# A change to a kernel

A Trainium2 kernel in raw Bass. Each change is traced through the code before it is run; then its result is given, and at the end why.

## The inputs

From the reference program:

~~~python
kernel_name = 'mk_seq_postln_d2_jaxref_r8_9afc93'
~~~

The reference program's inputs, by name, type and shape:

~~~text
L0_attn_hidden_states: float32 [4, 512, 256]
L0_attn_w_qkv: float32 [256, 768]
L0_attn_b_qkv: float32 [768]
L0_attn_w_out: float32 [256, 256]
L0_attn_b_out: float32 [256]
L0_ffn_amp_w: float32 [256, 256]
L0_ffn_amp_b: float32 [256]
L0_ffn_ph_w: float32 [256, 256]
L0_ffn_ph_b: float32 [256]
L0_ffn_ent_w: float32 [2, 256, 1024]
L0_ffn_ent_b: float32 [2, 1024]
L0_ffn_ent_pw: float32 [2, 1024, 256]
L0_ffn_ent_pb: float32 [2, 256]
L0_ffn_path_w: float32 [2, 2, 256, 256]
L0_ffn_path_b: float32 [2, 2, 256]
L0_ffn_phase: float32 [2, 2, 256]
L0_ffn_ln3_g: float32 [2, 256]
L0_ffn_ln3_b: float32 [2, 256]
L0_ffn_ln4_g: float32 [2, 256]
L0_ffn_ln4_b: float32 [2, 256]
L1_attn_cos: float32 [512, 16]
L1_attn_sin: float32 [512, 16]
L1_attn_Wq: float32 [256, 256]
L1_attn_Wk: float32 [256, 256]
L1_attn_Wv: float32 [256, 256]
L1_attn_Wo: float32 [256, 256]
L1_ffn_W1: float32 [6, 1024, 256]
L1_ffn_B1: float32 [6, 1024]
L1_ffn_W2: float32 [6, 256, 1024]
L1_ffn_B2: float32 [6, 256]
L1_ffn_LN_G: float32 [5, 256]
L1_ffn_LN_B: float32 [5, 256]
~~~

## The kernel

This version passes the check below. Parts that the changes do not touch are left out, as marked.

~~~python
from contextlib import ExitStack
import numpy as np
import concourse.bass as bass
from concourse import mybir
ALU = mybir.AluOpType
ACT = mybir.ActivationFunctionType
F32 = mybir.dt.float32
F32R = mybir.dt.float32r
I32 = mybir.dt.int32
P = 128
B, S, D = 4, 512, 256
RT = S // P
KC = D // P
NT = B * RT
H, DH = 16, 16
PAIRS = H // 2
SLOT = 64
STAGES = 4
M0 = 1024
MC0 = M0 // P
BLOCKS = 6
HID = 1024
FC = HID // P
EPS = 1e-5
MASKED = -1e30
ROUND_MAGIC = 1.5 * 2.0 ** 23
TWO_PI = (6.28125, float(np.float32(2 * np.pi - 6.28125)),
          float(2 * np.pi - 6.28125 - np.float64(np.float32(2 * np.pi - 6.28125))))
PI_F32 = float(np.float32(np.pi))
G_COL = 4 + 2 * MC0 + BLOCKS * FC
B_COL = G_COL + (BLOCKS - 1) * KC
SG_COL = B_COL + (BLOCKS - 1) * KC
# ... lines 33 to 39 stand in the diff
    def step(self, instruction):
        instruction.then_inc(self.sem, 1)
        self.n += 1
    def settle(self):
        self.eng.wait_ge(self.sem, self.n)
def bcast(ap, axis, shape):
    return ap.unsqueeze(axis).broadcast_to(shape)
RSQRT_MAGIC = 0x5F1FFFF9
STEP_2 = (0.703952253, 2.38924456)
STEP_3 = 0.375
VAR_FACTOR = 1.0 / (STEP_2[0] * STEP_3) ** 2
def rstd_steps(v, chain, w, tiles, y):
    stats, mv, var, t = w["stats"], w["mv"], w["var"], w["t"]
    for k in range(len(tiles)):
        ins = v.bn_stats(stats[:, k, :], tiles[k])
    chain.step(ins)
    yield
    chain.settle()
    for k in range(len(tiles)):
        ins = v.bn_aggr(mv[:, k, :], stats[:, k, :])
    chain.step(ins)
    yield
    chain.settle()
# ... lines 63 to 116 left out
def layernorm(*args):
    for _ in layernorm_steps(*args):
        pass
class Shared:
    pass
def sb(stack, nc, name, shape, dt=F32):
    return stack.enter_context(nc.sbuf_tensor(name, shape, dt))
def place(stack, nc, name, columns):
    sb(stack, nc, name, [P, columns])
    return nc.sbuf_base - 4 * columns
def put(nc, name, offset, column, shape, dt=F32, partitions=P):
    return nc.alloc_sbuf_tensor_at(name, [partitions, *shape], dt, offset=offset + 4 * column).ap()
def sems(stack, nc, names, of=""):
    return {n: stack.enter_context(nc.semaphore(of + n)) for n in names.split()}
def build(nc, A, out):
    g = Shared()
    top = ExitStack()
    with top:
        g.ps = top.enter_context(nc.psum_tensor("ps", [P, 8, 512], F32))
        g.lnw = {"stats": sb(top, nc, "ln_stats", [P, RT, 6]), "mv": sb(top, nc, "ln_mv", [P, RT, 2]),
                 "var": sb(top, nc, "ln_var", [P, RT]), "y": sb(top, nc, "ln_y", [P, RT]),
                 "t": sb(top, nc, "ln_t", [P, RT])}
        g.factors = sb(top, nc, "norm_factors", [P, 2, 2, RT])
# ... lines 140 to 146 stand in the diff
        g.xT_l = sb(top, nc, "xT_l", [P, B, KC, S], F32R)
        g.xn = sb(top, nc, "xn", [P, 2, RT, D])
        g.hs = sb(top, nc, "hs", [P, 2, RT, D])
        g.rsum = sb(top, nc, "rsum", [P, RT, D])
        g.x_a = sb(top, nc, "x_a", [P, NT, D])
# ... lines 152 to 164 stand in the diff
        g.mlp_b2 = put(nc, "mlp_b2", heads_T, second_half + 2 * (BLOCKS - 1) * D, [BLOCKS, D])
        g.x3_dram = nc.dram_tensor("x3_kept", (B, S, D), F32, kind="Internal").ap()
        g.wave = sems(top, nc, "a_trig v_h a_hh v_gated g_zero v_c p_lin v_mv g_scale g_chain a_norm p_T a_th v_tl a_l1 v_l1 v_chain "
                      "v_scale", "wave_")
        g.second = sems(top, nc, "blocks_in g_ones p_unit a_exp a_v v_unit p_kv v_bd p_num v_att v_z p_attT a_atth v_attl "
# ... lines 170 to 193 stand in the diff
WORK_AT = ((0, 0, "stack", (1, 0)), (0, 1, "x_T", 0), (0, 2, "stack", (1, 1)),
           (1, 0, "stack", (1, 2)), (1, 1, "x_T", 1), (1, 3, "stack", (1, 3)),
           (2, 0, "att_T", 0), (2, 1, "project", (2, 0)), (2, 2, "att_T", 1),
           (3, 0, "out", 0), (3, 1, "project", (2, 1)), (3, 3, "out", 1),
           (4, 0, "stack", (2, 0)), (4, 1, "project", (2, 2)), (4, 2, "stack", (2, 1)),
           (5, 0, "project", (2, 3)), (5, 1, "stack", (2, 2)), (5, 3, "stack", (2, 3)),
           (6, 0, "project", (3, 0)), (6, 1, "project", (3, 1)), (6, 2, "next_T", 0),
           (7, 0, "project", (3, 2)), (7, 1, "next_T", 1), (7, 3, "project", (3, 3)))
HIGH_AT = {(0, 0): (1, 1), (0, 2): (1, 2), (1, 1): (1, 3), (3, 2): (2, 0), (4, 0): (2, 1), (4, 3): (2, 2),
           (5, 2): (2, 3), (7, 2): (3, 0)}
LOW_AT = {(0, 1): (1, 1), (0, 3): (1, 2), (1, 2): (1, 3), (3, 3): (2, 0), (4, 1): (2, 1), (5, 0): (2, 2),
          (5, 3): (2, 3), (7, 3): (3, 0)}
FIRST_AT = ((2, 0, "bias", 0),)
LAST_AT = ((3, 1, "entangle", (0, 0)), (4, 0, "entangle", (0, 1)), (4, 1, "constant", 0),
           (4, 2, "entangle", (1, 0)), (5, 0, "entangle", (1, 1)), (5, 1, "constant", 1),
           (5, 3, "offset", 1), (6, 0, "offset", 3), (6, 1, "offset", 2))
MATRIX_AT = {1: 0, 0: 1, 3: 2, 2: 3}
MATRIX_NUMBER = {1: 1, 3: 2, 0: 3, 2: 4}
VALUES_AT = {(0, 3): ((1, 0), (1, 1)), (1, 0): ((1, 2),), (1, 1): ((1, 3),),
             (4, 3): ((2, 0), (2, 1)), (5, 0): ((2, 2),), (5, 2): ((2, 3),)}
PREVIOUS = ("att_T", "out", "next_T")
LOW_FIRST = ((0, 2), (2, 1))
BIAS_TILE_AT = ((5, 1), (5, 2), (5, 3), (6, 0))
# ... lines 217 to 236 left out
def exchange_list(when):
    table, uses = work_table(when), []
    for p in range(PAIRS):
        for r in range(RT):
            kind, arg = table.get((p, r), (None, None))
            if r == 1 and (p < PAIRS - 1 or when != "last"):
# ... lines 243 to 250 left out
        self.before, self.after = before, after
# ... lines 252 to 263 left out
def attention0(nc, A, g, top):
    ps, ident, ident_r, xn = g.ps, g.ident, g.ident_r, g.xn
    x_in, x_res = g.hs[:, 0, :, :], g.hs[:, 1, :, :]
    GROUPS = H // 4
    UH = H // 2
    UC = 3 * D // 2
    UP = UH // 2
    COLS = [S - P * i for i in range(RT)]
    OFF = [sum(COLS[:i]) for i in range(RT)]
    s = g.first = sems(top, nc, "ident_in rope_in const_in first_T first_p first_v first_s first_copied qkv_in0 qkv_in1 out_in wsplit_h wsplit_l g_wout const_v mask_v x_in xres_in g_res g_ones "
             "p_work work_read p_ex ex_read a_xT a_attT a_nT v_xT g_rope g_chain g_val a_stack stack_low "
             "p_max v_max v_neg m_row0 m_row1 p_score a_exp g_sel p_out a_out v_chain v_norm g_x1 "
             "phase_in v_turn a_sin v_mod mod_out mod_in small_in wave_rows_in path_in gate_in ent_in l1_in last_in "
             "v_bias v_matrix a_split v_split a_gate_h v_gate_l p_gate a_gate p_tail v_tail a_c")
    wqkv_h = put(nc, "wqkv_h", g.early, 0, [KC, 3 * D], F32R)
    wqkv_l = put(nc, "wqkv_l", g.early, 6 * D, [KC, 3 * D], F32R)
    x_h = put(nc, "x_h", g.early, 12 * D, [KC, S], F32R)
    x_l = put(nc, "x_l", g.early, 16 * D, [KC, S], F32R)
    raw_path = put(nc, "raw_path", g.early, 0, [4, KC, D])
    raw_gate = put(nc, "raw_gate", g.early, 8 * D, [KC, 2 * D])
    raw_pw1 = put(nc, "raw_pw1", g.early, 12 * D, [MC0, D])
    val = put(nc, "val", g.vals, 0, [RT, H, 2 * DH])
    att_h = put(nc, "att_h", g.vals, 8 * D, [KC, S], F32R)
    att_l = put(nc, "att_l", g.vals, 12 * D, [KC, S], F32R)
# ... lines 288 to 316 stand in the diff
               spare[:, UH * SLOT:2 * UH * SLOT].rearrange("p (h n) -> p h n", n=SLOT)))
    first_banks = ((0, 1), (2, 3), (4, 5), (2, 3))
    flat = probs[:, :, :, :].rearrange("p a b c -> p (a b c)")
    raw_qkv = flat[:, 0:KC * 3 * D].rearrange("p (c n) -> p c n", c=KC)
    raw_out = flat[:, KC * 3 * D:KC * 4 * D].rearrange("p (c n) -> p c n", c=KC)
    x_dram = A["L0_attn_hidden_states"].rearrange("b (t p) d -> p b t d", p=P)
    work, outputs, exchange = ps[:, 5, :], ps[:, 6, :], ps[:, 7, :]
    block = g.block = top.enter_context(nc.Block())
    def tile_number(i, half, t):
        return RT * (2 * i + half) + t
    def entries(eng, entry):
        entry(0, "first")
        for i in range(1, B - 1):
            entry(i, "loop")
        entry(B - 1, "last")
    def score_bank(r, o):
        return 2 + (2 * r + o) % 3
    def row_gain(st, c):
        at = SG_COL + (st - 1) * KC + c
        return g.bias_col[:, at:at + 1]
    HEADS_DONE = WORK.number(B - 2, "loop", ("project", (3, RT - 1))) if B > 2 else 0
    def wait(eng, sem, count):
        if not isinstance(count, int) or count > 0:
            eng.wait_ge(sem, count)
    @block.sync
    def _(sp):
        sp.dma_start(x_in, x_dram[:, 0, :, :]).then_inc(s["x_in"], 16)
        sp.dma_start(ident[:, :], A["c_ident"]).then_inc(s["ident_in"], 16)
        sp.dma_start(wave_phase[:, 0, :], A["L0_ffn_phase"].rearrange("l w d -> (l w d)")
                     .rearrange("(p k) -> p k", p=P)).then_inc(s["phase_in"], 16)
        sp.dma_start(rope[:, :, :, :], A["c_rope"]).then_inc(s["rope_in"], 16)
        sp.dma_start(b_qkv[:, :], A["L0_attn_b_qkv"].unsqueeze(0).broadcast_to([P, 3 * D])
                     ).then_inc(s["rope_in"], 16)
        sp.dma_start(raw_out, A["L0_attn_w_out"].rearrange("(c p) n -> p c n", p=P)).then_inc(s["out_in"], 16)
        sp.dma_start(q_mask[:, :], A["c_qmask"]).then_inc(s["const_in"], 16)
        sp.dma_start(b_out[:, :], A["L0_attn_b_out"].unsqueeze(0).broadcast_to([P, D])
# ... lines 353 to 358 left out
        for name, at, n in (("L0_ffn_amp_b", 0, 2), ("L0_ffn_ph_b", 2, 2)):
            sp.dma_start(bias_rows[at:at + n, :],
                         A[name].rearrange("(c p) -> c p", p=P)).then_inc(s["small_in"], 16)
        for name, at, n in (("L0_ffn_ent_b", 4, 2 * MC0), ("L1_ffn_B1", 20, BLOCKS * FC),
                            ("L1_ffn_LN_G", G_COL, (BLOCKS - 1) * KC), ("L1_ffn_LN_B", B_COL, (BLOCKS - 1) * KC)):
            sp.dma_start(bias_rows[at:at + n, :],
                         A[name].rearrange("l (c p) -> (l c) p", p=P)).then_inc(s["small_in"], 16)
        for st in range(STAGES - 1):
            name = ("L0_ffn_ln3", "L0_ffn_ln4")[st % 2]
            for which, at in (("_g", SG_COL), ("_b", SB_COL)):
                sp.dma_start(bias_rows[at + st * KC:at + (st + 1) * KC, :],
                             A[name + which][st // 2].rearrange("(c p) -> c p", p=P)).then_inc(s["small_in"], 16)
        sp.wait_ge(s["v_mod"], 1)
        sp.dma_start(mod_dram.rearrange("(p k) -> p k", p=P), wave_phase[:, 1, :]).then_inc(s["mod_out"], 16)
# ... lines 373 to 378 left out
        sp.dma_start(g.last_b, A["L0_ffn_ln4_b"][1:2, :].broadcast_to([P, D])).then_inc(s["last_in"], 16)
        def max_row(i, when, pair):
            sp.wait_ge(s["ex_read"], EXCHANGE.number(i, when, ("neg", pair)) + 1)
            p = pair % PAIRS
            for o in range(2):
                row = o * SLOT + 3 * DH
                sp.dma_start(heads_T[row:row + 1, p // UP, 0, p % UP, :].bitcast(F32).rearrange("o (t c) -> o t c", t=RT),
                             neg_rows[o * RT:(o + 1) * RT, p % 2, :].bitcast(F32)
                             ).then_inc(s[f"m_row{p % 2}"], 16)
        def entry(i, when):
# ... lines 389 to 391 left out
            for p in range(PAIRS):
                if p < PAIRS - 1 or when != "last":
# ... lines 394 to 397 left out
                if p == 5 and when == "last":
                    sp.wait_ge(s["p_work"], WORK.number(i, when, ("entangle", (0, 1))))
                    for n, name in enumerate(("L1_attn_Wq", "L1_attn_Wk", "L1_attn_Wv", "L1_attn_Wo")):
# ... lines 401 to 405 left out
    def _(pool):
        pool.memset(val[:, :, :, DH:2 * DH], 1.0).then_inc(s["g_ones"], 1)
        pool.wait_ge(s["rope_in"], 32)
        chain = Chain(pool, s["g_chain"])
        def heads_of(t):
            return qkv[:, t, :].rearrange("p (h c d) -> p h c d", h=UH, c=3)
        def rotate(i, when, half, t):
# ... lines 413 to 419 left out
            by_cos = turned[:, 0, :].rearrange("p (h c d) -> p h c d", h=UH, c=2)
            by_sin = turned[:, 1, :].rearrange("p (h c d) -> p h c d", h=UH, c=2)
            def table(w, lo, hi):
                return rope[:, w, t, lo:hi].unsqueeze(1).unsqueeze(1).broadcast_to([P, UH, 2, hi - lo])
# ... lines 424 to 428 left out
        def values(half, t):
            u = half % 2
            pool.tensor_copy(val[:, t, u * UH:(u + 1) * UH, 0:DH], heads_of(t)[:, :, 2, :]
                             ).then_inc(s["g_val"], 1)
        def select(i, p, r):
            pool.wait_ge(s["a_exp"], 2 * ((i * PAIRS + p) * RT + r + 1))
            diagonal = probs[:, p % 2, :, OFF[J_ORDER[r]]:OFF[J_ORDER[r]] + P]
            pool.affine_select(diagonal, diagonal, [[0, 2], [1, P]], ALU.is_ge, 0.0, base=0,
                               channel_multiplier=-1).then_inc(s["g_sel"], 1)
        def stack_low(i, half, t):
            pool.wait_ge(s["a_stack"], tile_number(i, half, t) + 1)
            heads = qkv[:, t, :].rearrange("p (h c d) -> p h c d", h=UH, c=3)
            pool.tensor_tensor(q_stack[:, :, DH:2 * DH], heads[:, :, 0, :],
                            q_stack[:, :, 0:DH].bitcast(F32), ALU.subtract)
            pool.tensor_tensor(k_stack[:, :, 2 * DH:3 * DH], heads[:, :, 1, :],
                            k_stack[:, :, 0:DH].bitcast(F32), ALU.subtract).then_inc(s["stack_low"], 1)
        def keep(b, t, last=False):
# ... lines 446 to 451 left out
            ins = pool.tensor_tensor(g.x_a[:, b * RT + t, :], xn[:, 0, t, :], g.last_b, ALU.add)
            if t == RT - 1:
                ins.then_inc(s["g_x1"], 1)
        def residual_bias(b, t):
            if t == 0:
                pool.wait_ge(s["xres_in"], 16 * b + 16)
            ins = pool.tensor_tensor(x_res[:, t, :], x_res[:, t, :], b_out[:, :], ALU.add)
            if t == RT - 1:
                ins.then_inc(s["g_res"], 1)
        def entry(i, when):
            table = work_table(when)
            for p in range(PAIRS):
# ... lines 464 to 482 left out
        for t in range(RT):
            if t == 2:
                pool.wait_ge(s["wsplit_h"], 3)
                pool.tensor_tensor(wout_l[:, :, :], raw_out, wout_h[:, :, :].bitcast(F32),
# ... lines 487 to 496 left out
    def _(act):
# ... lines 498 to 513 left out
        def stack_high(i, half, t, pair=stacks[0]):
            q_s, k_s = pair
            act.wait_ge(s["g_rope"], tile_number(i, half, t) + 1)
            heads = qkv[:, t, :].rearrange("p (h c d) -> p h c d", h=UH, c=3)
            act.activation(q_s.rearrange("p h (n d) -> p h n d", d=DH)[:, :, 0:3:2, :],
                           bcast(heads[:, :, 0, :], 2, [P, UH, 2, DH]), ACT.Copy)
            act.activation(k_s.rearrange("p h (n d) -> p h n d", d=DH)[:, :, 0:2, :],
                           bcast(heads[:, :, 1, :], 2, [P, UH, 2, DH]), ACT.Copy).then_inc(s["a_stack"], 1)
        def copy_k(i, when, half, t):
            u = half % 2
            act.wait_ge(s["p_work"], WORK.number(i, when, ("stack", (half, t))))
            act.activation(heads_T[:, u, 1, :, t * P:(t + 1) * P],
                           work.rearrange("p (b c) -> p b c", c=P), ACT.Copy).then_inc(s["work_read"], 1)
        def copy_q(i, when, half, t):
            u = half % 2
            act.wait_ge(s["p_ex"], EXCHANGE.number(i, when, ("stack", (half, t))))
            act.activation(heads_T[:, u, 0, :, t * P:(t + 1) * P],
                           exchange.rearrange("p (b c) -> p b c", c=P), ACT.Copy).then_inc(s["ex_read"], 1)
        def exponentials(i, p, r):
            j = J_ORDER[r]
            for o in range(2):
                act.wait_ge(s["p_score"], ((i * PAIRS + p) * RT + r) * 2 + o + 1)
                act.activation(probs[:, p % 2, o, OFF[j]:OFF[j] + COLS[j]],
                               ps[:, score_bank(r, o), 0:COLS[j]], ACT.Exp).then_inc(s["a_exp"], 1)
        def matrix_high(st):
            src = raw_path[:, MATRIX_AT[st], :, :]
            act.wait_ge(s["v_matrix"], MATRIX_NUMBER[st])
            if st == 0:
                ins = act.activation(g.stage_w_h[:, st, :, :], src, ACT.Copy)
            else:
                for c in range(KC):
                    ins = act.activation(g.stage_w_h[:, st, c, :], src[:, c, :], ACT.Copy, scale=row_gain(st, c))
# ... lines 546 to 552 left out
        raw_loads = [(raw_gate[:, :, n * D:(n + 1) * D], A[name].rearrange("(c p) n -> p c n", p=P), "gate_in")
                     for n, name in enumerate(("L0_ffn_amp_w", "L0_ffn_ph_w"))]
# ... lines 555 to 559 left out
        def copy_outputs(i, when, q, use):
            act.wait_ge(s["p_out"], i * GROUPS + q + 1)
            act.wait_ge(s["p_ex"], EXCHANGE.number(i, when, use))
            act.activation(out_T[:, :], outputs, ACT.Copy).then_inc(s["a_out"], 1)
        def entry(i, when):
            table = work_table(when)
            for p in range(PAIRS):
# ... lines 567 to 586 left out
        def first_copies(t):
            act.wait_ge(s["first_s"], t + 1)
            for n, bank in zip((1, 0), first_banks[t]):
                act.activation(heads_T[:, 0, n, :, t * P:(t + 1) * P], ps[:, bank, :].rearrange("p (b c) -> p b c", c=P),
# ... lines 591 to 597 left out
        act.activation(wave_phase[:, 2, :], wave_phase[:, 1, :], ACT.Sin, scale=0.5).then_inc(s["a_sin"], 1)
        act.activation(wave_phase[:, 3, :], wave_phase[:, 1, :], ACT.Sin).then_inc(s["a_sin"], 1)
# ... lines 600 to 607 left out
        act.activation(wout_h[:, :, :], raw_out, ACT.Copy).then_inc(s["wsplit_h"], 1)
        first_copies(RT - 1)
        stack_high(-1, 3, 0)
        act.activation(wave_phase[:, 2, 0:1], wave_phase[:, 3, 0:1], ACT.Exp)
# ... lines 612 to 619 left out
        act.wait_ge(s["v_split"], STAGES)
# ... lines 621 to 624 left out
        for n in range(2):
            ins = act.activation(g.stage_c_hl[:, n:STAGES:2, :], g.stage_c[:, 1 - n:STAGES:2, :], ACT.Copy)
# ... lines 627 to 633 left out
    def _(pe):
        pe.wait_ge(s["ident_in"], 16)
        def max_pass(i, p, t, unit_at):
# ... lines 637 to 643 left out
            for o in range(2):
                n = (i * PAIRS + p) * 2 * RT + 2 * t + o
                rows = slice(o * SLOT, (o + 1) * SLOT)
                pe.wait_ge(s["v_max"], n + 1)
                pe.matmul(ps[:, o, 0:(t + 1) * P], heads_T[rows, p // UP, 0, p % UP, t * P:(t + 1) * P],
                          heads_T[rows, p // UP, 1, p % UP, 0:(t + 1) * P], start=True, stop=True).then_inc(s["p_max"], 1)
        def score_pass(i, p, r):
            j = J_ORDER[r]
            if r == 0:
                pe.wait_ge(s[f"m_row{p % 2}"], 32 * (i * (PAIRS // 2) + p // 2 + 1))
            wait(pe, s["a_exp"], ((i * PAIRS + p) * RT + r) * 2 - (0 if r == 0 else 1))
            for o in range(2):
                rows = slice(o * SLOT, (o + 1) * SLOT)
                pe.matmul(ps[:, score_bank(r, o), 0:COLS[j]], heads_T[rows, p // UP, 1, p % UP, j * P:(j + 1) * P],
                          heads_T[rows, p // UP, 0, p % UP, j * P:S], start=True, stop=True).then_inc(s["p_score"], 1)
        def value_pass(i, q, r):
# ... lines 660 to 664 left out
            pe.wait_ge(s["g_sel"], (i * PAIRS + 2 * q + 1) * RT + r + 1)
            for h in range(4):
                rows = 2 * DH * h
                mm = pe.matmul(outputs[rows:rows + 2 * DH, j * P:S], val[:, j, 4 * q + h, :],
                               probs[:, h // 2, h % 2, OFF[j]:OFF[j] + COLS[j]],
# ... lines 670 to 672 left out
        def max_rows(i, when, p, pair):
            pe.wait_ge(s["v_neg"], pair + 3)
            pe.wait_ge(s["ex_read"], EXCHANGE.number(i, when, ("neg", p)))
            pe.transpose(exchange[:, 0:P].bitcast(F32R), neg_max[:, :], ident_r[:, :]).then_inc(s["p_ex"], 1)
        def transpose_outputs(i, when, q):
            pe.wait_ge(s["a_out"], i * GROUPS + q + 2)
            pe.wait_ge(s["ex_read"], EXCHANGE.number(i, when, ("group", q if when != "after" else -1)))
            for t in range(RT):
                mm = pe.transpose(exchange[:, t * P:(t + 1) * P], out_T[:, t * P:(t + 1) * P], ident[:, :])
# ... lines 682 to 690 left out
        def turn_stack(bank, heads):
            for p in range(UP):
                mm = pe.transpose(bank[:, p * P:(p + 1) * P].bitcast(F32R),
                                  heads[:, 2 * p:2 * p + 2, :].rearrange("p a b -> p (a b)"), ident_r[:, :])
            return mm
        def project_out(bank, half):
            for t in (2 * half, 2 * half + 1):
                n = 0
                for c in range(KC):
                    for x, w in ((att_h, wout_h), (att_h, wout_l), (att_l, wout_h)):
# ... lines 701 to 704 left out
        def use_work(i, when, kind, arg):
# ... lines 706 to 711 left out
            elif kind == "stack":
                pe.wait_ge(s["stack_low"], tile_number(i, *arg) + 1)
                mm = turn_stack(work, k_stack)
            elif kind == "out":
                mm = project_out(work, arg)
            elif kind == "bias":
                pe.wait_ge(s["small_in"], 96 + 16 * 2 * (STAGES - 1))
                mm = pe.transpose(work[:, 0:BIAS_COLS], bias_rows[:, :], ident[0:BIAS_COLS, 0:BIAS_COLS])
# ... lines 720 to 739 left out
                                   raw_path[:, MATRIX_AT[arg], c, :], start=(c == 0), stop=(c == KC - 1))
            else:
                if kind == "x_T":
                    pe.wait_ge(s["x_in"], 16 * (i + 2))
                    src = x_in
                elif kind == "att_T":
                    pe.wait_ge(s["ex_read"], EXCHANGE.number(i, when, ("group", -1)) + 1)
                    src = att
                else:
                    pe.wait_ge(s["v_norm"], i + 1)
                    src = xn[:, 0, :, :]
                for t in range(RT):
                    mm = pe.transpose(work[:, t * P:(t + 1) * P], src[:, t, arg * P:(arg + 1) * P], ident[:, :])
            mm.then_inc(s["p_work"], 1)
            if kind == "stack":
                pe.wait_ge(s["ex_read"], EXCHANGE.number(i, when, (kind, arg)))
                mm = turn_stack(exchange, q_stack)
                mm.then_inc(s["p_ex"], 1)
        def keep_busy(bank, count):
            for _ in range(count):
                pe.matmul(bank, wout_h[:, 0, 0:P], wout_h[:, :, :].rearrange("p c d -> p (c d)"), start=True, stop=True)
        def entry(i, when):
# ... lines 762 to 773 stand in the diff
                        value_pass(i, p // 2 - 1, r + 2)
                    elif p == 0 and r < 2 and when != "first":
                        value_pass(i - 1, GROUPS - 1, r + 2)
                    row_next = r == 1 and (p < PAIRS - 1 or when != "last")
                    if row_next and p != 1:
                        max_rows(i, when, p + 1, i * PAIRS + p + 1)
                    if (p, r) in table:
                        use_work(i, when, *table[p, r])
                    if row_next and p == 1:
                        max_rows(i, when, p + 1, i * PAIRS + p + 1)
                    if group_at(p, r, when):
                        transpose_outputs(i, when, p // 2 - 1)
                    if (p, r) in KEEP_AT[when]:
                        count, use = KEEP_AT[when][p, r]
                        wait(pe, s["work_read"], WORK.number(i, when, use))
                        keep_busy(work, count)
        def first_project(half, t, bank):
            project(ps[:, bank, :], half, t).then_inc(s["first_p"], 1)
        def first_stack(t):
            pe.wait_ge(s["stack_low"], t + 1)
            for bank, heads in zip(first_banks[t], stacks[t % 2][::-1]):
                mm = turn_stack(ps[:, bank, :], heads)
            mm.then_inc(s["first_s"], 1)
# ... lines 797 to 824 left out
        for t in range(RT):
# ... lines 826 to 830 left out
            if t == 2:
                score_pass(0, 0, 0)
# ... lines 833 to 843 left out
        pe.wait_ge(s["a_exp"], 2 * B * PAIRS * RT)
# ... lines 845 to 851 left out
        turn_tail(att, 0)
# ... lines 853 to 856 left out
        for half in range(2):
# ... lines 858 to 865 left out
    def _(v):
# ... lines 867 to 871 left out
        v.memset(neg_max[:, :].bitcast(F32), 0.0)
        for pair in stacks:
            for heads in pair:
                ins = v.memset(heads[:, :, 3 * DH:SLOT].bitcast(F32), 0.0)
        chain.step(ins)
        chain.settle()
        for _, heads in stacks:
            ins = v.memset(heads[:, :, 3 * DH:3 * DH + 1].bitcast(F32), 1.0)
# ... lines 880 to 883 left out
        phase, turn, sin_half, sin_full = (wave_phase[:, n, :] for n in range(4))
# ... lines 885 to 888 left out
        before = phase
# ... lines 890 to 894 left out
        def maximum(i, p, t):
            if t == 0:
                v.wait_ge(s["v_neg"], i * PAIRS + p + 1)
            for o in range(2):
                v.wait_ge(s["p_max"], (i * PAIRS + p) * 2 * RT + 2 * t + o + 1)
                v.tensor_tensor_reduce(
                    ps[:, o, 0:(t + 1) * P], ps[:, o, 0:(t + 1) * P], q_mask[:, S - (t + 1) * P:S],
                    1.0, MASKED, ALU.add, ALU.max,
                    top_score[:, p % 2, o * RT + t:o * RT + t + 1]).then_inc(s["v_max"], 1)
        def negate(i, p):
            v.wait_ge(s["v_max"], (i * PAIRS + p + 1) * 2 * RT + 2)
            v.tensor_scalar(neg_max[:, 0:2 * RT], top_score[:, p % 2, :], -1.0, None,
                            ALU.mult).then_inc(s["v_neg"], 1)
        def take_rows(i, when, key, pair, half):
            v.wait_ge(s["p_ex"], EXCHANGE.number(i, when, ("neg", key)))
            wait(v, s[f"m_row{pair}"], 32 * half)
            v.tensor_copy(neg_rows[:, pair, :], ps[0:2 * RT, 7, 0:P]).then_inc(s["ex_read"], 1)
        def take_outputs(i, when, q):
            v.wait_ge(s["p_ex"], EXCHANGE.number(i, when, ("group", q if when != "after" else -1)))
            o = exchange.rearrange("p (t h d) -> p t h d", t=RT, h=4)
            chain.step(v.reciprocal(inv[:, :, :], o[:, :, :, DH]))
            chain.settle()
            q = q % GROUPS
            v.tensor_tensor(
                att[:, :, 4 * q * DH:4 * (q + 1) * DH].rearrange("p t (h d) -> p t h d", h=4),
                o[:, :, :, 0:DH], bcast(inv[:, :, :], 3, [P, RT, 4, DH]), ALU.mult).then_inc(s["ex_read"], 1)
# ... lines 921 to 932 left out
        def take_work(i, when, kind, arg):
            v.wait_ge(s["p_work"], WORK.number(i, when, (kind, arg)))
            if kind == "project":
# ... lines 936 to 939 left out
                v.tensor_tensor(qkv[:, t, :], work[:, 0:UC], b_qkv[:, u * UC:(u + 1) * UC], ALU.add
                                ).then_inc(s["work_read"], 1)
            elif kind == "bias":
                v.tensor_copy(g.bias_col[:, :], work[:, 0:BIAS_COLS]).then_inc(s["work_read"], 1)
# ... lines 944 to 973 left out
        def matrix_low(st):
            src = raw_path[:, MATRIX_AT[st], :, :]
            v.wait_ge(s["a_split"], MATRIX_NUMBER[st])
            if st == 0:
                ins = v.tensor_tensor(g.stage_w_l[:, st, :, :], src, g.stage_w_h[:, st, :, :].bitcast(F32),
                                      ALU.subtract)
            else:
                for c in range(KC):
                    ins = v.scalar_tensor_tensor(g.stage_w_l[:, st, c, :], src[:, c, :], row_gain(st, c),
                                                 g.stage_w_h[:, st, c, :].bitcast(F32), ALU.mult, ALU.subtract)
# ... lines 984 to 1028 left out
        def entry(i, when):
            table = work_table(when)
            slots = [(p, r) for p in range(PAIRS) for r in range(RT)]
            norm = iter(())
            work_ahead = prepare()
            for n, (p, r) in enumerate(slots):
                kind, arg = table.get(slots[n - 1], (None, None)) if n else (None, None)
                turned = kind in ("x_T", "att_T", "next_T")
                if turned and (p, r) in LOW_FIRST:
                    low(i, when, kind, arg)
                row_next = r == 1 and (p < PAIRS - 1 or when != "last")
                if row_next and p == 5:
                    take_rows(i, when, p + 1, (p + 1) % 2, i * (PAIRS // 2) + (p + 1) // 2)
                if p + 2 < PAIRS:
                    maximum(i, p + 2, r)
                elif when != "last":
                    maximum(i + 1, p + 2 - PAIRS, r)
                if row_next and p != 5:
                    take_rows(i, when, p + 1, (p + 1) % 2, i * (PAIRS // 2) + (p + 1) // 2)
                if turned and (p, r) not in LOW_FIRST:
# ... lines 1049 to 1056 left out
                if r == RT - 1:
                    if p + 2 < PAIRS:
                        negate(i, p + 2)
                    elif when != "last":
                        negate(i + 1, p + 2 - PAIRS)
# ... lines 1062 to 1071 left out
        def first_add(half, t, bank):
# ... lines 1073 to 1078 left out
            v.tensor_tensor(qkv[:, t, :], ps[:, bank, 0:UC], b_qkv[:, u * UC:(u + 1) * UC], ALU.add
                            ).then_inc(s["first_v"], 1)
        def first_low(t):
            v.wait_ge(s["a_stack"], t + 1)
            heads = qkv[:, t, :].rearrange("p (h c d) -> p h c d", h=UH, c=3)
            q_s, k_s = stacks[t % 2]
            v.tensor_tensor(q_s[:, :, DH:2 * DH], heads[:, :, 0, :], q_s[:, :, 0:DH].bitcast(F32), ALU.subtract)
            v.tensor_tensor(k_s[:, :, 2 * DH:3 * DH], heads[:, :, 1, :], k_s[:, :, 0:DH].bitcast(F32),
# ... lines 1087 to 1131 left out
        for half in range(2):
# ... lines 1133 to 1144 left out
        for n in range(2):
            rows = g.stage_c_hl[32:64, n:STAGES:2, :]
            ins = v.tensor_tensor(rows, g.stage_c[32:64, 1 - n:STAGES:2, :], rows.bitcast(F32), ALU.subtract)
# ... lines 1148 to 1185 left out
    act.activation(g.xT_h[:, b, :, :], g.amp[:, b, :, :], ACT.Copy).then_inc(g.wave["a_hh"], 1)
def gated_low(v, g, b):
    v.wait_ge(g.wave["a_hh"], b + 1)
    v.tensor_tensor(g.xT_l[:, b, :, :], g.amp[:, b, :, :], g.xT_h[:, b, :, :].bitcast(F32), ALU.subtract
                    ).then_inc(g.wave["v_gated"], 1)
def rest(nc, A, g, out):
    ps, ident, xn, hs, block = g.ps, g.ident, g.xn, g.hs, g.block
    first, wave, second, feed = g.first, g.wave, g.second, g.feed
    amp, tanh, half = g.amp, g.tanh, g.half
    END = STAGES - 1
    LAST = BLOCKS - 1
    HB = B * FC
    UNITS = KC + RT
    NUM = P + P // DH
    sel = put(nc, "sel", g.early, 16 * D, [P], F32R)
    last_g = put(nc, "last_g", g.early, 16 * D + P, [D])
    q = put(nc, "q", g.probs, 0, [2, KC, S])
    k = put(nc, "k", g.probs, 2 * KC * S, [2, RT, D])
    v1 = put(nc, "v1", g.heads, 0, [2, RT, KC, P + 1])
    ex = put(nc, "ex", g.stage_c_place, 0, [2, S])
    pos = put(nc, "pos", g.small, 0, [2, S])
    att = put(nc, "att1", g.small, 4 * D, [RT, D])
# ... lines 1208 to 1217 stand in the diff
    t = put(nc, "norm_t", g.small, NORM + 10 * RT, [RT])
# ... lines 1219 to 1234 stand in the diff
    x3_last = hs[:, (B - 1) % 2, :, :]
    xT32 = hs[:, B % 2, :, :].rearrange("p t d -> p (t d)").rearrange("p (c s) -> p c s", c=KC)
    y_dram = out.rearrange("b (t p) d -> p b t d", p=P)
    x3 = g.x3_dram.rearrange("b (t p) d -> p b t d", p=P)
    TURN = ((0, (0, 3)), (1, (1, 0)), (2, (1, 1)), (3, (1, 2)))
    def banks(b):
        return [ps[:, 2 * b + k // 2, (k % 2) * D:(k % 2 + 1) * D] for k in range(RT)]
    def sums(b):
        return amp[:, b, :, :].rearrange("p c s -> p (c s)").rearrange("p (t d) -> p t d", d=D)
    def normed(b):
        return (xn, hs)[b // 2][:, b % 2, :, :]
    NORMS = [("stage", st, b) for st in range(STAGES) for b in range(B) if (st, b) < (END, 2)]
    NORMS += [("sum", 0), ("stage", END, 2), ("sum", 1), ("stage", END, 3)]
    ON_VECTOR = [("stage", 0, 0), ("stage", END, 0), ("sum", 0), ("sum", 1), ("sum", 2)]
    WHOLE = [("sum", 2), ("sum", 3), *(("next", b) for b in range(B))]
    ON_GPSIMD = [key for key in NORMS + WHOLE if key not in ON_VECTOR]
    def number(*key):
        return NORMS.index(key) + 1
    def normalised(eng, *key):
        if key in WHOLE:
            eng.wait_ge(second["g_whole"], WHOLE.index(key) + 1)
        else:
# ... lines 1257 to 1266 left out
    def attention_weights():
        return ((g.wq_h, g.wkv_h[:, :, 0:D], g.wkv_h[:, :, D:2 * D], g.wo_h),
                (g.wq_l, g.wkv_l[:, :, 0:D], g.wkv_l[:, :, D:2 * D], g.wo_l))
# ... lines 1270 to 1289 left out
    def _(sp):
# ... lines 1291 to 1294 left out
        sp.dma_start(blocks, A["c_blocks"]).then_inc(second["blocks_in"], 16)
# ... lines 1296 to 1334 left out
    def _(pool):
# ... lines 1336 to 1366 left out
        for b in (2, 3):
            whole(("sum", b), g.x_b[:, b * RT:(b + 1) * RT, :], sums(b))
# ... lines 1369 to 1396 left out
    def _(pe):
        def linear(st, b):
# ... lines 1399 to 1402 left out
            for t in range(RT):
                n = 0
                for c in range(KC):
                    for x, w in ((g.xT_h, g.stage_w_h), (g.xT_h, g.stage_w_l), (g.xT_l, g.stage_w_h)):
                        pe.matmul(banks(b)[t], x[:, b, c, t * P:(t + 1) * P], w[:, st, c, :], start=(n == 0), stop=False)
                        n += 1
                mm = pe.matmul(banks(b)[t], sel, g.stage_c_hl[:, st, :], start=False, stop=True)
# ... lines 1410 to 1416 left out
        def final_turn(b, c):
# ... lines 1418 to 1422 left out
            for t in range(RT):
                mm = pe.transpose(ps[:, turn_bank(b, c), t * P:(t + 1) * P], g.x_b[:, b * RT + t, c * P:(c + 1) * P],
                                  ident[:, :])
            mm.then_inc(wave["p_T"], 1)
        def unit(b, at):
# ... lines 1428 to 1437 left out
            for c in range(KC):
                if j < KC:
                    cols = slice(j * P, (j + 1) * P)
                    parts = ((g.wq_h[:, c, cols], g.xT_h[:, b, c, :]), (g.wq_h[:, c, cols], g.xT_l[:, b, c, :]),
                             (g.wq_l[:, c, cols], g.xT_h[:, b, c, :]))
                else:
                    cols = slice((j - KC) * P, (j - KC + 1) * P)
                    parts = ((g.xT_h[:, b, c, cols], g.wkv_h[:, c, :]), (g.xT_h[:, b, c, cols], g.wkv_l[:, c, :]),
                             (g.xT_l[:, b, c, cols], g.wkv_h[:, c, :]))
# ... lines 1447 to 1463 left out
        def numerators(b, half):
# ... lines 1465 to 1471 left out
            for t in (2 * half, 2 * half + 1):
                for m in range(KC):
                    mm = pe.matmul(ps[:, 3 + t % 2, m * NUM:(m + 1) * NUM], q[:, b % 2, m, t * P:(t + 1) * P],
                                   bd[:, m, :], start=True, stop=True)
            mm.then_inc(second["p_num"], 1)
        def transpose_attention(b):
# ... lines 1478 to 1483 left out
            for c in range(KC):
                for t in range(RT):
                    mm = pe.transpose(ps[:, 5 + c, t * P:(t + 1) * P], att[:, t, c * P:(c + 1) * P], ident[:, :])
                mm.then_inc(second["p_attT"], 1)
        def project(b):
            pe.wait_ge(second["v_attl"], KC * (b + 1))
            for t in range(RT):
                n = 0
                for c in range(KC):
                    for x, w in ((att_h, g.wo_h), (att_h, g.wo_l), (att_l, g.wo_h)):
# ... lines 1494 to 1522 left out
        def hidden(i, b, tiles=range(FC)):
            early = i == 0
            for f in tiles:
                n = b * FC + f
                if f == 0:
                    if early and b < B - 1:
# ... lines 1529 to 1532 left out
                if b == 0 and f % 2 == 0 and not early:
                    pe.wait_ge(feed["v_w"], i * 8 - 4 + f // 2 + 1)
                if early and n < 3:
                    pe.wait_ge(second["a_exp"], B * UNITS - 2 + n)
                    pe.wait_ge(second["a_v"], B * RT)
                elif early and n in (*range(3, FC), FC + 1, FC + 2):
                    pe.wait_ge(feed["a_g"], n - 2)
                elif early and n == FC:
# ... lines 1541 to 1550 left out
        def output(i, b):
# ... lines 1552 to 1558 left out
            for t in range(RT):
                k = 0
                for f in range(FC):
                    for x, w in ((G_h, w2_h), (G_h, w2_l), (G_l, w2_h)):
# ... lines 1563 to 1567 left out
        def output_last():
            pe.wait_ge(feed["v_gl"], (LAST + 1) * HB)
            for t in range(RT):
                k = 0
                for f in range(FC):
                    for x, w in ((G_h, w2_h), (G_h, w2_l), (G_l, w2_h)):
# ... lines 1574 to 1598 left out
        pe.wait_ge(first["v_split"], STAGES)
# ... lines 1600 to 1610 left out
        for at in range(UNITS):
# ... lines 1612 to 1648 left out
        for at in range(2, UNITS):
# ... lines 1650 to 1672 left out
    def _(act):
# ... lines 1674 to 1690 left out
        def output_of_wave(b):
            scale, shift = factors(act, "sum", b)
            for k in range(RT):
                ins = act.activation(g.x_b[:, b * RT + k, :], sums(b)[:, k, :], ACT.Identity,
                                     bias=shift[:, k:k + 1], scale=scale[:, k:k + 1])
            ins.then_inc(wave["a_norm"], 1)
        def unit(b, at):
            n = b * UNITS + at
            j = UNIT[at]
            width = S if j < KC else D
# ... lines 1701 to 1749 left out
        def gelu(i, b, f):
# ... lines 1751 to 1760 left out
            act.activation(G32[n % 4], bank, ACT.Gelu, bias=bias)
# ... lines 1762 to 1813 left out
        for at in (3, 4):
# ... lines 1815 to 1846 left out
        for at in range(3, UNITS):
# ... lines 1848 to 1870 left out
    def _(v):
# ... lines 1872 to 1929 left out
        def unit(b, at):
            n = b * UNITS + at
            j = UNIT[at]
            width = S if j < KC else D
# ... lines 1934 to 1942 left out
        def block_diagonal(b):
# ... lines 1944 to 1949 left out
            v.tensor_tensor(bd[:, :, 0:P], kv[:, :, 0:P], bcast(blocks[:, 0:P], 1, [P, KC, P]), ALU.mult)
            v.tensor_tensor(bd[:, :, P:NUM], kv[:, :, P:P + 1].broadcast_to([P, KC, NUM - P]),
                            bcast(blocks[:, P:NUM], 1, [P, KC, NUM - P]), ALU.mult).then_inc(second["v_bd"], 1)
        def divide(b, half):
# ... lines 1954 to 1956 left out
            o = ps[:, 3:5, 0:KC * NUM].rearrange("p t (m n) -> p t m n", m=KC)
            v.tensor_scalar(z[:, :, :, :], o[:, :, :, P:NUM], 1e-6, None, ALU.add).then_inc(second["v_z"], 1)
# ... lines 1959 to 1963 left out
            for i in range(2):
                ins = v.tensor_tensor(
                    att[:, 2 * half + i, :].rearrange("p (m h d) -> p m h d", m=KC, d=DH),
                    o[:, i, :, 0:P].rearrange("p m (h d) -> p m h d", d=DH),
                    bcast(z[:, i, :, :], 3, [P, KC, P // DH, DH]), ALU.mult)
# ... lines 1969 to 1974 left out
        def residual_next(b):
# ... lines 1976 to 1978 left out
            v.tensor_tensor(g.rsum[:, :, :], ps[:, 5:7, :].rearrange("p a (b c) -> p (a b) c", c=D),
                            g.x_b[:, b * RT:(b + 1) * RT, :], ALU.add).then_inc(second["v_sum"], 1)
# ... lines 1981 to 1987 left out
        def weight_low(i, w):
            v.wait_ge(feed["a_w"], i * 8 + w + 1)
            v.tensor_tensor(piece(w, w1_l, w2_l), raw_piece(w), piece(w, w1_h, w2_h).bitcast(F32), ALU.subtract
# ... lines 1991 to 2001 left out
        def gelu_low(i, b, f):
            n = b * FC + f
            v.wait_ge(feed["a_g"], i * HB + n + 1)
            v.tensor_tensor(G_l[b % 2][f], G32[n % 4], G_h[b % 2][f].bitcast(F32),
# ... lines 2006 to 2168 left out
        for at in range(2, UNITS):
# ... lines 2170 to 2219 left out
def shape_constants():
    q = np.arange(P)
    kmask = np.where(q[:, None] > q[None, :], np.float32(MASKED), np.float32(0))
    qmask = np.zeros((P, S), np.float32)
    qmask[:, S - P:] = kmask.T
    inv_freq = (np.float32(1.0) / np.float32(10000.0) ** (np.arange(0, 4, 2, dtype=np.float32) / np.float32(4)))
    angle = np.arange(S, dtype=np.float32)[:, None] * inv_freq[None, :].astype(np.float32)
    angle = np.concatenate([angle, angle], axis=1)
    sign = np.array([-1, -1, 1, 1], np.float32)
    rope = np.stack([np.cos(angle), np.sin(angle) * sign]).astype(np.float32)
    rope = rope.reshape(2, RT, P, 4).transpose(2, 0, 1, 3)
    heads = (q[:, None] // DH == q[None, :] // DH).astype(np.float32)
    column = (q[:, None] // DH == np.arange(P // DH)[None, :]).astype(np.float32)
    return {"c_ident": np.eye(P, dtype=np.float32), "c_kmask": kmask, "c_qmask": qmask,
            "c_rope": np.ascontiguousarray(rope), "c_blocks": np.concatenate([heads, column], axis=1)}
def kernel(**inputs):
# ... lines 2236 to 2241 left out
    out = nc.dram_tensor("out", (B, S, D), F32, kind="ExternalOutput").ap()
# ... lines 2243 to 2245 left out
~~~

## The check

Each version is built for the chip and then run in the instruction-level simulator with its race detector on. The run must end, and the outputs must be finite and agree with the reference within bounds. A version can fail by a data race, a semaphore race, a deadlock, NaN or inf, wrong values, a read of memory that it has not written, or a refusal by the build. The simulator fills memory that was never written with NaN and refuses most reads of bytes that still belong to an earlier tile. The race detector takes semaphore waits and drains, with what follows from them, as order. Queue order serves between TensorE's matmuls and transposes, except in the row-tile case below; on another engine it does not order a compute instruction's write after an earlier compute instruction's read, whatever the distance. It also counts as data races, when nothing orders them, two engines on one PSUM bank and 32-partition quadrant, reads included; two matmuls from different row tiles of one tiling mode into one bank and quadrant; and two Pool instructions in which different Q7 cores both read or both write the same 16 partitions, the cores being counted from each operand's start partition. A wait on an engine's compute instruction covers its earlier compute instructions. Most reads of SBUF or PSUM bytes last written under another tensor's name are refused, padding included.

## Change 1, to the kernel above

~~~diff
--- before.py
+++ after.py
@@ -33,7 +33,7 @@
 SB_COL = SG_COL + (STAGES - 1) * KC
 BIAS_COLS = SB_COL + (STAGES - 1) * KC
 STAGE_ORDER = (1, 3, 0, 2)
-LINE = 512
+HALF = 16
 class Chain:
     def __init__(self, eng, sem):
         self.eng, self.sem, self.n = eng, sem, 0
@@ -140,7 +140,7 @@
         g.scale = sb(top, nc, "norm_scale", [P, 4, RT])
         g.shift = sb(top, nc, "norm_shift", [P, 4, RT])
         g.bias_col = sb(top, nc, "bias_col", [P, BIAS_COLS])
-        sb(top, nc, "line_fill", [P, -(nc.sbuf_base + 31 & ~31) % LINE // 4])
+        g.top_score = sb(top, nc, "top_score", [P, 2, 2 * RT])
         g.ident = sb(top, nc, "ident", [P, P])
         g.ident_r = sb(top, nc, "ident_r", [P, P], F32R)
         g.xT_h = sb(top, nc, "xT_h", [P, B, KC, S], F32R)
@@ -152,13 +152,18 @@
         g.w1_raw = sb(top, nc, "w1_raw", [P, KC, HID])
         g.w2_raw = sb(top, nc, "w2_raw", [P, FC, D])
         g.pre = sems(top, nc, "w1_in w2_in rows_in")
-        heads_T = place(top, nc, "heads_T_place", 2 * PAIRS * S)
+        g.early = place(top, nc, "early", 20 * D)
+        g.x_b = put(nc, "x_b", g.early, 0, [NT, D])
+        g.half = g.x_b.rearrange("p (b n) d -> p b (n d)", b=B).rearrange("p b (c s) -> p b c s", c=KC)
+        heads_T = place(top, nc, "heads_T_place", 2 * PAIRS * S + HALF)
+        g.rope_place = heads_T + 4 * 2 * PAIRS * S
+        g.vals = place(top, nc, "vals", 16 * D + HALF) + 4 * HALF
         g.heads_T = put(nc, "heads_T", heads_T, 0, [2, 2, PAIRS // 2, S], F32R)
-        g.stage_w_h, g.stage_w_l = (put(nc, "stage_w" + hl, heads_T, n * STAGES * KC * D, [STAGES, KC, D], F32R)
+        g.stage_w_h, g.stage_w_l = (put(nc, "stage_w" + hl, heads_T, HALF + n * STAGES * KC * D, [STAGES, KC, D], F32R)
                                     for n, hl in enumerate(("_h", "_l")))
         g.w1_h, g.w1_l = (put(nc, "w1" + hl, heads_T, n * KC * HID, [KC, HID], F32R)
                           for n, hl in enumerate(("_h", "_l")))
-        second_half = PAIRS * S
+        second_half = PAIRS * S + HALF
         g.amp = put(nc, "amp", heads_T, second_half, [B, KC, S])
         g.mlp_g = put(nc, "mlp_g", heads_T, second_half, [BLOCKS - 1, D])
         g.mlp_b = put(nc, "mlp_b", heads_T, second_half + (BLOCKS - 1) * D, [BLOCKS - 1, D])
@@ -170,24 +175,21 @@
                         "p_proj v_sum g_whole g_xa x3_out0 x3_out1 p_T a_xh v_xl a_w1 v_w1", "second_")
         g.feed = sems(top, nc, "p_T a_T v_T a_w v_w p_hid a_g v_gl p_out v_sum v_norm g_mul g_res g_bb "
                       "x3_in0 x3_in1 y_out0 y_out1 g_x3 p_last v_y", "feed_")
-        g.early = place(top, nc, "early", 20 * D)
-        g.x_b = put(nc, "x_b", g.early, 0, [NT, D])
-        g.half = g.x_b.rearrange("p (b n) d -> p b (n d)", b=B).rearrange("p b (c s) -> p b c s", c=KC)
-        g.vals = place(top, nc, "vals", 16 * D)
-        g.wq_h, g.wq_l, g.wo_h, g.wo_l = (put(nc, name, g.vals, n * KC * D, [KC, D], F32R) for n, name in
-                                          ((0, "wq_h"), (1, "wq_l"), (6, "wo_h"), (7, "wo_l")))
+        g.wq_h, g.wq_l, g.wo_h, g.wo_l = (put(nc, name, g.vals, at + n * KC * D, [KC, D], F32R) for at, n, name in
+                                          ((0, 2, "wq_h"), (0, 3, "wq_l"), (-HALF, 0, "wo_h"), (-HALF, 1, "wo_l")))
         g.wkv_h, g.wkv_l = (put(nc, name, g.vals, n * KC * D, [KC, 2 * D], F32R) for n, name in
-                            ((2, "wkv_h"), (4, "wkv_l")))
-        g.probs = place(top, nc, "probs_place", 20 * D)
+                            ((4, "wkv_h"), (6, "wkv_l")))
+        g.probs = place(top, nc, "probs_place", 20 * D + HALF)
         g.tanh = put(nc, "tanh", g.probs, 0, [B, KC, S])
-        g.stage_c_hl = put(nc, "stage_c_hl", g.probs, 16 * D, [STAGES, D], F32R)
-        g.heads = place(top, nc, "heads", 10 * D)
+        g.stage_c_hl = put(nc, "stage_c_hl", g.probs, 16 * D + HALF, [STAGES, D], F32R)
+        g.heads = place(top, nc, "heads", 8 * D + HALF)
+        g.keys = place(top, nc, "keys", 2 * D)
         g.gate_h, g.gate_l = (put(nc, "gate" + hl, g.heads, n * KC * 2 * D, [KC, 2 * D], F32R)
                               for n, hl in enumerate(("_h", "_l")))
         g.stage_c_place = place(top, nc, "stage_c_place", STAGES * D)
         g.stage_c = put(nc, "stage_c", g.stage_c_place, 0, [STAGES, D])
-        g.small = place(top, nc, "small", 20 * D - 16)
-        g.last_b = put(nc, "last_b", g.small, 20 * D - 16 - D, [D])
+        g.small = place(top, nc, "small", 20 * D - 80)
+        g.last_b = put(nc, "last_b", g.small, 20 * D - 80 - D, [D])
         attention0(nc, A, g, top)
         rest(nc, A, g, out)
 J_ORDER = (0, 3, 1, 2)
@@ -288,29 +290,29 @@
     probs = put(nc, "probs", g.probs, 0, [2, 2, sum(COLS)])
     qkv = put(nc, "qkv", g.heads, 0, [RT, UC])
     q_stack = put(nc, "q_stack", g.heads, 6 * D, [UH, SLOT], F32R)
-    k_stack = put(nc, "k_stack", g.heads, 8 * D, [UH, SLOT], F32R)
+    k_stack = put(nc, "k_stack", g.keys, 0, [UH, SLOT], F32R)
     heads_T = g.heads_T
-    wout_h = put(nc, "wout_h", g.small, 0, [KC, D], F32R)
-    wout_l = put(nc, "wout_l", g.small, 512, [KC, D], F32R)
-    q_mask = put(nc, "q_mask", g.small, 1024, [S])
-    rope = put(nc, "rope", g.small, 1536, [2, RT, 4])
-    b_qkv = put(nc, "b_qkv", g.small, 1568, [3 * D])
-    b_out = put(nc, "b_out", g.small, 2336, [D])
-    turned = put(nc, "turned", g.small, 2592, [2, 2 * UH * 4])
-    wave_phase = put(nc, "wave_phase", g.small, 2720, [4, 4 * D // P])
-    bias_rows = put(nc, "bias_rows", g.small, 2752, [P], F32, BIAS_COLS)
+    wout_h = put(nc, "wout_h", g.small, HALF, [KC, D], F32R)
+    wout_l = put(nc, "wout_l", g.small, HALF + 512, [KC, D], F32R)
+    q_mask = put(nc, "q_mask", g.small, 1040, [S])
+    rope = put(nc, "rope", g.rope_place, 0, [2, RT, 4])
+    b_qkv = put(nc, "b_qkv", g.small, 1552, [3 * D])
+    b_out = put(nc, "b_out", g.small, 2320, [D])
+    turned = put(nc, "turned", g.small, 2576, [2, 2 * UH * 4])
+    wave_phase = put(nc, "wave_phase", g.small, 2704, [4, 4 * D // P])
+    bias_rows = put(nc, "bias_rows", g.small, 2736, [P], F32, BIAS_COLS)
     mod, ent_pb = g.x_a[:, 12:16, :], g.x_a[:, 8:10, :]
     ent_t = ([g.w2_raw[:, m, :] for m in range(MC0)],
              [(g.xn[:, 1, :, :], g.hs[:, 0, :, :])[m // 4][:, m % 4, :] for m in range(MC0)])
     raw_pw = (g.w1_raw[:, :, :].rearrange("p c (m d) -> p (c m) d", d=D), raw_pw1)
     raw_l1 = g.w2_raw[:, :, :].rearrange("p (n c) d -> p n c d", c=KC)
     mod_dram = nc.dram_tensor("wave_mod", (4 * D,), F32, kind="Internal").ap()
-    out_T = put(nc, "out_T", g.small, 2880, [S])
-    neg_max = put(nc, "neg_max", g.small, 3392, [P], F32R)
-    top_score = put(nc, "top_score", g.small, 3520, [2, 2 * RT])
-    neg_rows = put(nc, "neg_rows", g.small, 3536, [2, P], F32R, 2 * RT)
-    inv = put(nc, "inv", g.small, 3792, [RT, 4])
-    att = put(nc, "att", g.small, 3808, [RT, D])
+    out_T = put(nc, "out_T", g.small, 2864, [S])
+    neg_max = put(nc, "neg_max", g.small, 3376, [P], F32R)
+    top_score = g.top_score
+    neg_rows = put(nc, "neg_rows", g.small, 3504, [2, P], F32R, 2 * RT)
+    inv = put(nc, "inv", g.small, 0, [RT, 4])
+    att = put(nc, "att", g.small, 3760, [RT, D])
     spare = att_h[:, :, :].rearrange("p a d -> p (a d)")
     stacks = ((q_stack, k_stack),
               (spare[:, 0:UH * SLOT].rearrange("p (h n) -> p h n", n=SLOT),
@@ -762,12 +764,12 @@
             table = work_table(when)
             for p in range(PAIRS):
                 for r in range(RT):
+                    if (i, p, r) != (0, 0, 0):
+                        score_pass(i, p, r)
                     if p + 2 < PAIRS:
                         max_pass(i, p + 2, r, (i, when))
                     elif when != "last":
                         max_pass(i + 1, p + 2 - PAIRS, r, (i, when))
-                    if (i, p, r) != (0, 0, 0):
-                        score_pass(i, p, r)
                     if p % 2 and r >= 2:
                         value_pass(i, p // 2, r - 2)
                     elif p % 2 == 0 and r < 2 and p:
@@ -1208,10 +1210,10 @@
     att_h = put(nc, "att1_h", g.small, 8 * D, [KC, S], F32R)
     att_l = put(nc, "att1_l", g.small, 12 * D, [KC, S], F32R)
     SMALL = 18 * D
-    blocks = put(nc, "blocks", g.small, SMALL, [NUM])
-    bd = put(nc, "bd", g.small, SMALL + NUM, [KC, NUM])
-    z = put(nc, "z", g.small, SMALL + 3 * NUM, [2, KC, P // DH])
-    NORM = SMALL + 3 * NUM + 4 * P // DH
+    blocks = put(nc, "blocks", g.early, 16 * D + P + D, [NUM])
+    bd = put(nc, "bd", g.small, SMALL, [KC, NUM])
+    z = put(nc, "z", g.small, SMALL + 2 * NUM, [2, KC, P // DH])
+    NORM = SMALL + 2 * NUM + 4 * P // DH
     mv = put(nc, "norm_mv", g.small, NORM, [4, RT, 2])
     scale, shift = g.scale, g.shift
     var = put(nc, "norm_var", g.small, NORM + 8 * RT, [RT])
@@ -1219,16 +1221,16 @@
     u = put(nc, "norm_u", g.small, NORM + 12 * RT, [RT])
     scale1, shift1 = g.factors[:, 0, :, :], g.factors[:, 1, :, :]
     even_h = [(g.early, 0), (g.early, 1), (g.early, 2), (g.early, 3), (g.vals, 0), (g.vals, 1), (g.vals, 2), (g.vals, 3)]
-    even_l = [(g.vals, 4), (g.vals, 5), (g.early, 8), (g.early, 9), (g.probs, 0), (g.probs, 1), (g.probs, 4), (g.probs, 5)]
-    odd_h = [(g.probs, 8), (g.probs, 9), (g.heads, 4), (g.small, 8), (g.early, 4), (g.early, 5),
+    even_l = [(g.vals, 4), (g.vals, 5), (g.early, 8), (g.early, 9), (g.stage_c_place, 0), (g.stage_c_place, 1),
+              (g.small, 0), (g.small, 1)]
+    odd_h = [(g.probs, 0), (g.probs, 1), (g.keys, 0), (g.small, 8), (g.early, 4), (g.early, 5),
              (g.small, 2), (g.small, 3)]
     odd_l = [(g.vals, 6), (g.vals, 7), (g.early, 6), (g.early, 7), (g.small, 4), (g.small, 5), (g.small, 6), (g.small, 7)]
     G_h, G_l = ([[put(nc, f"G{hl}{n}_{f}", place, at * S, [S], F32R) for f, (place, at) in enumerate(places)]
                  for n, places in enumerate(both)] for hl, both in (("_h", (even_h, odd_h)), ("_l", (even_l, odd_l))))
-    G32 = [put(nc, f"G32_{n}", *place, [S]) for n, place in
-           enumerate(((g.stage_c_place, 0), (g.stage_c_place, S), (g.small, 0), (g.small, S)))]
+    G32 = [put(nc, f"G32_{n}", g.probs, HALF + at * S, [S]) for n, at in enumerate((4, 5, 8, 9))]
     w2_h = [put(nc, f"w2_h{n}", g.heads, n * 2 * D, [2, D], F32R) for n in range(4)]
-    w2_l = [put(nc, f"w2_l{n}", g.probs, at * 2 * D, [2, D], F32R) for n, at in enumerate((2, 3, 6, 7))]
+    w2_l = [put(nc, f"w2_l{n}", g.probs, HALF + at * 2 * D, [2, D], F32R) for n, at in enumerate((2, 3, 6, 7))]
     w1_h, w1_l = g.w1_h, g.w1_l
     raw_l1 = g.w2_raw[:, :, :].rearrange("p (n c) d -> p n c d", c=KC)
     w1_in, w2_in, rows_in = g.pre["w1_in"], g.pre["w2_in"], g.pre["rows_in"]
~~~

### Trace

1. Hunks in order.
 - `LINE` goes and `HALF = 16` comes.
 - `line_fill` goes; `g.top_score` (16 columns) becomes its own tensor.
 - `early` is placed before `heads_T_place`. `heads_T_place` grows by 16 columns, and `rope_place` sits at its column 8192. `vals` grows by 16 and `g.vals` starts 16 in. `stage_w`, `amp` and the `mlp_*` rows shift by 16.
 - In `vals`, `wo_h`/`wo_l` move from units 6, 7 to -16 and 496; `wq_*` move to units 2, 3, and `wkv_*` to 4 and 6.
 - `probs` grows by 16. `stage_c_hl` shifts by 16. `heads` splits into `heads` (8D+16) and `keys` (2D). `small` shrinks to 20D-80.
 - The `attention0` buffers in `small` are renumbered; `rope`, `top_score` and `k_stack` leave it or move.
 - TensorE issues `score_pass` before `max_pass` in each slot.
 - `blocks` moves to `early` column 4480; `bd`, `z` and `NORM` move down.
 - `even_l`, `odd_h`, `G32` and `w2_l` are placed anew.

2. Space, in 4-byte columns. The small tensors through `bias_col` take 24+8+8+8+8+16+16+16+104 = 208, with 32-byte padding, and `top_score` makes 224. The identities add 256 (480), `xT_h`/`xT_l` 8192 (8672), `xn`/`hs` 4096 (12768), `rsum` 1024, `x_a` 4096 and raw weights 4096 (21984). Then `early` 5120 (27104), `heads_T_place` 8208 (35312), `vals` 4112 (39424), probs 5136 (44560), heads 2064, keys 512, stage_c 1024 and small 5040 end at 53200. The Trainium skill's SBUF page gives about 208 KiB usable, which is 53248 columns. The old sum, with a fill of 16, is 53200. The new one is no larger and fits.

3. Does `rope` (32 columns) fit? It starts at `heads_T` column 8192; 16 columns remain in that place and the next 16 are the skipped head of `vals`. The place is 32832 bytes, a multiple of 32, so the two are adjacent. `val` starts at `g.vals`. No overlap.

4. `attention0` inside `small`: `inv` 0-16, `wout_h` 16-528, `wout_l` 528-1040, `q_mask` 1040-1552, `b_qkv` 1552-2320, `b_out` 2320-2576, `turned` 2576-2704, `wave_phase` 2704-2736, `bias_rows` 2736-2864, `out_T` 2864-3376, `neg_max` 3376-3504, `neg_rows` 3504-3760, `att` 3760-4784, `last_b` 4784-5040. It is exactly tiled and closes.

5. Does the swap on TensorE deadlock? `score_pass(i,p,0)` needs `m_row`, fed by `take_rows` in slot (p-1,1), which needs only `max_pass` calls up to that slot. For r=1..3 it needs `a_exp` from the previous score. At (0,1), it needs 1 exponential; its banks are 4 and 2, and exponential (0, o=0) has freed bank 2. At (0,3), banks 2 and 3 need 5 exponentials. At the last slot (7,3), the count follows the same form. None of these waits needs the `max_pass` of the same slot. The row-tile reuse of bank 2 remains ordered by the `a_exp` wait. No cycle appears.

6. Does the swap drop an order on `heads_T`? `max_pass` of pair p ran two pairs before `score_pass` of p, so its waits still come first. Both read before `use_work` signals `p_work`. That closes.

7. `blocks` occupies `early` 4480-4616. `raw_pw1` (3072-5120) lay there before. The wait before `sp.dma_start(blocks, ...)` is left out. Later `even_l` entries 2 and 3 are `(g.early, 8)` and `(g.early, 9)`, columns 4096-5120, which cover `blocks`. `block_diagonal(3)` reads `blocks` on VectorE and `gelu_low` for f=2 writes there on VectorE. The position of one against the other is left out.

8. `G32` is now `HALF + at * S` in probs. G32[0] is 2064-2576, over k[0]. G32[1] is 2576-3088. `k` starts at 2048 with 1024 columns per parity, so k[1] is 3072-4096, and G32[1] covers its first 16 columns. k[1] holds batch 3. Is it dead when gelu n=1 writes? Hidden tile n=1 waits for `a_exp` >= 23 and `a_v` >= 16, which alone do not say that the kv products of batch 3 ended. If those products are issued earlier on TensorE, `p_hid` covers them; that order is left out.

9. `wo_h` is now `vals` -16..496 and `wo_l` 496..1008. `even_h` still names `(g.vals, 0)` and `(g.vals, 1)` for f=4, 5, columns 0-1024. ScalarE's side of gelu therefore writes G_h[0][4] over `wo_h` and part of `wo_l`. Before the change those columns held `wq_h` and `wq_l`, while `wo` lay at units 6 and 7, used only by `odd_l` (batch 1).

10. Can f=4 of batch 0 come before `project(3)`, which reads `g.wo_h` and `g.wo_l`? `hidden` takes `tiles`, and n=0, 1, 2 wait for `a_exp` 22, 23, 24. A call behind `project(3)` would not need these, since `project(3)` waits for `v_attl` 8, which follows the numerators and so every exponential. The tiles are thus meant to start before that projection. For n=3..7 the wait is `a_g` >= n-2, a rotation over three banks, as fits attention still holding banks 3 to 6. The old `even_l` in probs 0, 1, 4, 5 likewise avoids q[1] and k[1], the batch 3 buffers.

11. Nothing printed orders the G_h write for n=4 after `project(3)`. `p_hid` covers only TensorE work issued earlier, and `a_g` >= 2 for n=4 says nothing on `wo`. The body of gelu and the last TensorE sequence are left out, so a covering order is possible but not shown.

12. `even_l` 4..7 now lie in `ex` and `pos`, which are finished with the units. `odd_h` entry 2 in `keys` meets no live tensor of the second attention. `z` 4880-4912 and norm to 4964 stay inside `small`.

13. Space, banks and the swapped passes hold. The weight is on lifetimes at the change of phase: `wo` under G_h[0][4..5], then k[1] under G32[1], then `blocks` under `even_l`. The first is the strongest. The forecast is unordered accesses between ScalarE's write and TensorE's reads of `wo`, with a pass possible if the omitted sequence places the projection first.

Verdict before the run: it fails with a data race (chance of passing: 42 in 100).

### Result

The version failed with a data race.

~~~text
RaceCondition: Single-core race (core 0)
READ(wo_h_61) without proper synchronization with prior op WRITE(G_h0_4_5618) which is Activation instruction #675, but this READ is only synchronized with Activation instructions through #671.
Prior Instruction I-11908 : ACT Activation out=[dt.float32r@G_h0_4_5618_set:[[512, 128], [1, 512]]] in=[dt.float32@ps_set+512:[[4096, 128], [1, 512]], dt.float32@bias_col_set+24:[[100, 128], [1, 1]], 1, 0] func=ActivationFunctionType.Gelu  update:S[feed_a_g]++1
Current Instruction I-7557 :  PE Matmult wait:S[second_v_attl]>=8 out=[dt.float32@ps_set+2560:[[4096, 128], [1, 256]]] in=[dt.float32r@wo_h_61_set:[[512, 128], [1, 256]], dt.float32r@att1_h_5605_set:[[1024, 128], [1, 128]]] start_tensor_calc=True stop_tensor_calc=False tile_size=(128, 128) tile_position=(0, 0) 
~~~

## Trying a fix

Steps 9 and 11 found this: `G_h0_4` is `(g.vals, 0)`, columns 0 to 512, over `wo_h` at -16 to 496. Activation #675 wrote it, while the projection's Matmult was synchronized only through #671. `G_h0_5` overlaps `wo_l` likewise. Swapping both places with `odd_l`'s first two restores batch-1-only reuse.

~~~diff
--- before.py
+++ after.py
@@ -1221,10 +1221,10 @@
     u = put(nc, "norm_u", g.small, NORM + 12 * RT, [RT])
     scale1, shift1 = g.factors[:, 0, :, :], g.factors[:, 1, :, :]
-    even_h = [(g.early, 0), (g.early, 1), (g.early, 2), (g.early, 3), (g.vals, 0), (g.vals, 1), (g.vals, 2), (g.vals, 3)]
+    even_h = [(g.early, 0), (g.early, 1), (g.early, 2), (g.early, 3), (g.vals, 6), (g.vals, 7), (g.vals, 2), (g.vals, 3)]
     even_l = [(g.vals, 4), (g.vals, 5), (g.early, 8), (g.early, 9), (g.stage_c_place, 0), (g.stage_c_place, 1),
               (g.small, 0), (g.small, 1)]
     odd_h = [(g.probs, 0), (g.probs, 1), (g.keys, 0), (g.small, 8), (g.early, 4), (g.early, 5),
              (g.small, 2), (g.small, 3)]
-    odd_l = [(g.vals, 6), (g.vals, 7), (g.early, 6), (g.early, 7), (g.small, 4), (g.small, 5), (g.small, 6), (g.small, 7)]
+    odd_l = [(g.vals, 0), (g.vals, 1), (g.early, 6), (g.early, 7), (g.small, 4), (g.small, 5), (g.small, 6), (g.small, 7)]
     G_h, G_l = ([[put(nc, f"G{hl}{n}_{f}", place, at * S, [S], F32R) for f, (place, at) in enumerate(places)]
                  for n, places in enumerate(both)] for hl, both in (("_h", (even_h, odd_h)), ("_l", (even_l, odd_l))))
~~~

`G_h0_4` and `G_h0_5` now cover `wkv_l`, whose reads end with the units; tile n=2 waits for all 24 exponentials. `odd_l` covers `wo_h` and `wo_l` in batch 1, as in the passing version. No space is added. The remaining risk is a fault hidden behind this one: `even_l` over `blocks`, `ex` or `pos`, whose order rests on left-out lines. A pass is more likely than not. Chance of passing: 77 in 100.

The patched version passed the check.

The pass shows that no access to `wo` is left unordered in the simulator; the patched version was not run on a chip. The patch cures the fault, adds no wait and keeps every move of the change. "batch-1-only reuse" is too narrow: `G_l[b % 2]` takes `odd_l` for batches 1 and 3. That the reads of `wkv_l` "end with the units", and that `G_l` of batch 1 is written after `project(3)`, rests partly on left-out lines. The printed code shows no second place to mend.

## Why change 1 failed

The rule, from the check, is that semaphore waits or drains, with what follows from them, must order these two accesses of different engines, and here the write has to come after the read: a wait of the read on the write would quiet the message, but TensorE would then read Gelu output as weights. Before the change these lines met `wq_h` and `wq_l`.

A chip could be harmed: nothing shown keeps Gelu output from overwriting the live weights before `project(3)` has read them, and the Trainium skill's overview page calls unsynchronised access to one memory a real hazard. No chip run was made.

The trace in hindsight. Step 9 decided it, with the overlap of G_h[0][4] on `wo_h`; step 10 read the early start of the tiles from the `a_exp` waits of 22, 23 and 24. One detail of step 9 is off: `odd_l` serves batches 1 and 3, not batch 1 alone. The verdict does not depend on it.

Steps 7, 8, 10, 11 and 12 rested partly on left-out lines; the order of hidden tiles against `project(3)` was inferred, and the message confirms that the read lacks an order after the write.

The doubts on `blocks` under `even_l` and on k[1] under G32[1] keep the same placements in the patched version, so the simulator run finds no fault there.

To carry over. When buffers that share a place are permuted, list every later tenant of the new columns, including tables the diff leaves alone such as `even_h`, and check that each first write is ordered after the moved buffer's last read.
